# A change to a kernel

A Trainium2 kernel in Tile. Each change is traced through the code before it is run; then its result is given, and at the end why.

## The inputs

The reference program's inputs, by name, type and shape:

~~~text
L0_attn_x: float32 [16, 512, 128]
L0_attn_Wq: float32 [128, 128]
L0_attn_bq: float32 [128]
L0_attn_Wk: float32 [128, 128]
L0_attn_bk: float32 [128]
L0_attn_Wv: float32 [128, 128]
L0_attn_bv: float32 [128]
L0_attn_Wo: float32 [128, 128]
L0_attn_bo: float32 [128]
L0_ffn_gate_w: float32 [8, 128]
L0_ffn_w1: float32 [8, 512, 128]
L0_ffn_w2: float32 [8, 128, 512]
L0_ffn_w3: float32 [8, 512, 128]
~~~

## The kernel

This version passes the check below. Parts that the changes do not touch are left out, as marked.

~~~python
import math
from contextlib import ExitStack
import concourse.bass as bass
import concourse.tile as tile
from concourse import mybir
from concourse._compat import with_exitstack
from concourse.masks import make_identity
F32 = mybir.dt.float32
F32R = mybir.dt.float32r
BF16 = mybir.dt.bfloat16
AF = mybir.ActivationFunctionType
ALU = mybir.AluOpType
AX = mybir.AxisListType
P = 128
NHEADS = 16
DK = 8
NG = 4
# ... lines 18 to 24 stand in the diff
LN_EPS = 1e-5
DEN_MIN = 1e-9
JITTER2 = 0.02
@with_exitstack
def post_ln_layer(
    ctx: ExitStack,
    tc: tile.TileContext,
    x: bass.AP,
    wqT: bass.AP,
    bq: bass.AP,
    wkT: bass.AP,
    bk: bass.AP,
    wvT: bass.AP,
    bv: bass.AP,
    woT: bass.AP,
    bo: bass.AP,
    gateT: bass.AP,
    w1T: bass.AP,
    w2T: bass.AP,
    w3T: bass.AP,
    out: bass.AP,
):
    nc = tc.nc
    B, L, D = x.shape
    E, F = w1T.shape[1], w1T.shape[2]
    NT = L // P
    NFC = F // P
    SCALE = 1.0 / math.sqrt(DK)
    assert D == P and L == 512 and NT == 4
    const = ctx.enter_context(tc.tile_pool(name="const", bufs=1))
    work = ctx.enter_context(tc.tile_pool(name="work", bufs=2))
    small = ctx.enter_context(tc.tile_pool(name="small", bufs=2))
    ps = ctx.enter_context(tc.tile_pool(name="ps", bufs=1, space=bass.MemoryType.PSUM))
    group = ctx.enter_context(tc.tile_pool(name="group", bufs=3))
    dram = ctx.enter_context(tc.tile_pool(name="dram", bufs=2, space=bass.MemoryType.DRAM))
    banks = ps.tile([P, 8, 512], F32, name="banks")
    SCORES, MAXIMA, HIDDEN, ELSE, AV = 0, 2, 4, 6, 7
    freed = {k: 0 for k in range(AV)}
    held = []
    shared = [True]
    dealt = [0]
    def age(*ks):
        return min(dealt[0] - freed[k] if k in freed else -1 for k in ks)
    def take(k):
        del freed[k]
        return k
    def release(*ks):
        for k in ks:
            assert k not in freed
            freed[k] = dealt[0]
# ... lines 75 to 77 left out
        k = home
        return take(k), take(k + 1)
    def pair(ks):
        return banks[:, ks[0] : ks[1] + 1, :]
    def one(dtype=F32):
        def worth(k):
            return age(k, k ^ 1) - 800 if k < ELSE else min(age(k), 800)
        k = max((k for k in sorted(freed) if shared[0] or k >= ELSE), key=worth)
        held.append(take(k))
        bank = banks[:, k, :]
# ... lines 88 to 94 stand in the diff
        def __getattr__(self, name):
            op = getattr(nc.vector, name)
            def counted(*args, **kwargs):
                wide = max(a[:].free_size() for a in args if hasattr(a, "shape"))
                self.walked += wide + self.ISSUE
                return op(*args, **kwargs)
            return counted
    dve = Counted()
    def turned(out, src, identity):
        nc.tensor.transpose(out, src, identity)
        dealt[0] += P
    ident = const.tile([P, P], F32, name="ident")
    make_identity(nc, ident)
    xts = {}
    def load_x(b):
        xt = work.tile([P, NT, D], F32, tag="xt", name=f"xt{b}")
# ... lines 111 to 113 left out
    dense = const.tile([P, 4, D], F32, name="dense")
    for i, w in enumerate((wqT, wkT, wvT, woT)):
        nc.sync.dma_start(dense[:, i, :], w)
    gate = const.tile([P, E], F32, name="gate")
    nc.sync.dma_start(gate, gateT)
    bvb = const.tile([P, D], F32, name="bvb")
    nc.sync.dma_start(bvb, bv.partition_broadcast(P))
    bob = const.tile([P, D], F32, name="bob")
    nc.sync.dma_start(bob, bo.partition_broadcast(P))
    bqk = const.tile([P, 2], F32, name="bqk")
    for i, bias in enumerate((bq, bk)):
# ... lines 125 to 127 left out
    for i in range(NOPS):
        qts.append(const.tile([P, 2, L], F32R, name=f"qt{i}"))
        kts.append(const.tile([P, 2, L], F32R, name=f"kt{i}"))
        mts.append(const.tile([P, 2, L], BF16, name=f"mt{i}"))
    ones_b = const.tile([P, P], BF16, name="ones_b")
    nc.gpsimd.memset(ones_b, 1.0)
    ident_b = const.tile([P, P], BF16, name="ident_b")
    dve.tensor_copy(ident_b, ident)
    keymask = const.tile([P, 1], F32, name="keymask")
# ... lines 137 to 139 left out
    for i in range(2):
        va = const.tile([P, NT, NHEADS, HV], F32, name=f"vaug{i}")
        nc.gpsimd.memset(va, 0.0)
        nc.gpsimd.memset(va[:, :, :, 16:18], 2.0)
        dve.tensor_scalar(
            va[:, 0, :, 17:18], va[:, 0, :, 17:18], keymask, None, ALU.mult
        )
        vaugs.append(va)
    revidx = const.tile([P, E], F32, name="revidx")
    for e in range(E):
        dve.memset(revidx[:, e : e + 1], float(E - e))
    mhalf = const.tile([P, NT], F32, name="mhalf")
    dve.memset(mhalf, -0.5)
    WROW = 2 * F + NFC * D
    wcat = dram.tile([E * P, WROW], F32, name="wcat")
    def concat_weights(part):
# ... lines 156 to 167 stand in the diff
        before, before, pattern=[[1, P]], compare_op=ALU.is_gt, fill=0.0, base=0,
        channel_multiplier=-1,
    )
    zeros = const.tile([P, ZW], F32, name="zeros")
    nc.gpsimd.memset(zeros, 0.0)
    ones = const.tile([P, P], F32, name="ones")
    nc.gpsimd.memset(ones, 1.0)
    ones8 = const.tile([P, E], F32, name="ones8")
# ... lines 176 to 184 stand in the diff
    pidx_i = const.tile([P, 1], mybir.dt.int32, name="pidx_i")
# ... lines 186 to 204 stand in the diff
        mv = small.tile([P, NT, 2], F32, tag="lnmv", name=f"lnmv{tag}")
        for t in range(NT):
            dve.bn_stats(st[:, t, :], z[:, t, :])
            if t % 2 == 1:
                yield None
        for t in range(NT):
            dve.bn_aggr(mv[:, t, :], st[:, t, :])
        rs = small.tile([P, NT], F32, tag="lnrs", name=f"lnrs{tag}")
        dve.tensor_scalar_add(rs, mv[:, :, 1], LN_EPS)
        nc.gpsimd.tensor_tensor(rs, rs, mhalf, ALU.pow)
        yield REST
        yield None
        off = small.tile([P, NT], F32, tag="lnoff", name=f"lnoff{tag}")
        dve.scalar_tensor_tensor(off, mv[:, :, 0], -1.0, rs, ALU.mult, ALU.mult)
        for t in range(NT):
            nc.scalar.activation(
                dst[:, t, 0:D], z[:, t, :], AF.Identity, bias=off[:, t : t + 1],
                scale=rs[:, t : t + 1],
            )
    ONE = "one"
    PAIR = "pair"
    TURN = "turn"
    POOL = "pool"
# ... lines 228 to 231 left out
    def project(b):
        xt = xts[b]
        yield ONE
        pt = one()
# ... lines 236 to 239 left out
        qkrows[b] = [
            dram.tile([NHEADS, HR, L], F32, tag=f"{n}row", name=f"{n}row{b}") for n in "qk"
        ]
        for i, rows in enumerate(qkrows[b]):
# ... lines 244 to 246 left out
            hi = work.tile([P, L], F32R, tag=f"hi{i}", name=f"hi{i}_{b}", bufs=1)
            nc.scalar.activation(hi, qk, AF.Identity, bias=bqk[:, i : i + 1])
            lo = work.tile([P, L], F32R, tag=f"lo{i}", name=f"lo{i}_{b}", bufs=1)
# ... lines 250 to 254 left out
    def values(b):
        yield ONE
        xt, xT = xts.pop(b), xTs.pop(b)
        xb = work.tile([P, NT, D], F32, tag="xb", name=f"xb{b}", bufs=3)
        nc.gpsimd.tensor_tensor(
            xb, xt, bob.unsqueeze(1).to_broadcast([P, NT, D]), ALU.add
        )
        va = vaugs[b % 2]
        pv = one()
        for t in range(NT):
            mm(pv[:, t * D : (t + 1) * D], xT[:, t * P : (t + 1) * P], dense[:, 2, :])
        dve.tensor_tensor(
            va[:, :, :, 0:DK],
            pv.rearrange("p (t h d) -> p t h d", t=NT, d=DK),
            bvb.rearrange("p (h d) -> p h d", d=DK).unsqueeze(1).to_broadcast([P, NT, NHEADS, DK]),
            ALU.add,
        )
        nc.gpsimd.tensor_copy(va[:, 1:NT, :, DK : 2 * DK], va[:, 1:NT, :, 0:DK])
        dve.tensor_scalar(
            va[:, 0, :, DK : 2 * DK], va[:, 0, :, 0:DK], keymask, None, ALU.mult
        )
        xbs[b], vas[b] = xb, va
# ... lines 277 to 279 left out
        for o, rows in zip(operands(b, half), qkrows[b]):
# ... lines 281 to 284 left out
    def maxima(b, n):
        half, s, t, m = n // 16, n // 8 % 2, n // 2 % 4, 1 - n % 2
        qt, kt, _ = operands(b, half)
        if n % 16 == 0:
            nms[b, half] = small.tile([P, NT, 2, 4], F32, tag="nm", name=f"nm{b}_{half}")
        ks = take_pair(MAXIMA)
        pm = pair(ks)
        for u in range(2):
            at = slice(HR * (2 * m + u), HR * (2 * m + u + 1))
# ... lines 294 to 299 left out
        dve.tensor_reduce(nm, pair(ks), AX.X, ALU.max, negate=True)
# ... lines 301 to 327 left out
    def scores(b, n):
        g, c, m = n // 8, n // 2 % 4, n % 2
        qt, kt, mt = operands(b, g // 2)
        ks = take_pair(SCORES)
        pc = pair(ks)
        for first in (True, False):
            for u in range(2):
                at = HR * (2 * m + u)
# ... lines 336 to 351 left out
        nc.scalar.activation(ex, pair(ks), AF.Exp, scale=SCALE)
# ... lines 353 to 367 left out
    def after_attention(b, grp):
        at = work.tile([P, NT, D], F32, tag="turned", name=f"at{b}")
# ... lines 370 to 378 left out
        dve.scalar_tensor_tensor(
            heads[:, :, 17], heads[:, :, 16], DEN_MIN, heads[:, :, 17], ALU.mult, ALU.max
        )
        den = small.tile([P, n, 2], F32, tag="den", name=f"den{b}")
        dve.reciprocal(den, heads[:, :, 16:18])
        yield None
        both = work.tile([P, n, 2, DK], F32, tag="wide", name=f"both{b}")
        dve.tensor_tensor(
            both,
            heads[:, :, 0:16].rearrange("p h (s d) -> p h s d", d=DK),
            den.unsqueeze(3).to_broadcast([P, n, 2, DK]),
            ALU.mult,
        )
        nc.gpsimd.tensor_tensor(
            at.rearrange("p t (h d) -> p (t h) d", d=DK), both[:, :, 0, :], both[:, :, 1, :], ALU.add
# ... lines 394 to 397 left out
        pa = one()
        transposed(pa, [at[:, t, :] for t in range(NT)])
        aT = work.tile([P, L], F32, tag="turned", name=f"aT{b}")
        nc.scalar.copy(aT, pa)
        yield ONE
        pa = one()
        for t in range(NT):
            mm(pa[:, t * D : (t + 1) * D], aT[:, t * P : (t + 1) * P], dense[:, 3, :])
        z = work.tile([P, NT, D], F32, tag="z", name=f"z{b}", bufs=3)
        dve.tensor_tensor(
# ... lines 408 to 454 stand in the diff
        yield ONE
        pg = one()
        for t in range(NT):
            mm(pg[:, t * E : (t + 1) * E], x1T[:, t * P : (t + 1) * P], gate)
        lg = small.tile([P, 2, NT, E], F32, tag="lg", name=f"lg{b}")
        nc.scalar.copy(lg[:, 0, :, :], pg[:, 0 : NT * E].rearrange("p (t e) -> p t e", e=E))
        mx = small.tile([P, 2, NT], F32, tag="mx", name=f"mx{b}")
        oh = small.tile([P, 2, NT, E], F32, tag="oh", name=f"oh{b}")
        ix = small.tile([P, 2, NT], F32, tag="ix", name=f"ix{b}")
        wide = [P, NT, E]
        for s in range(2):
            yield None
            if s == 1:
                dve.scalar_tensor_tensor(
                    lg[:, 1, :, :], oh[:, 0, :, :], -BIG, lg[:, 0, :, :], ALU.mult, ALU.add
                )
            dve.tensor_reduce(mx[:, s, :], lg[:, s, :, :], AX.X, ALU.max)
            eq = small.tile(wide, F32, tag="eq", name=f"eq{b}_{s}")
            dve.tensor_tensor(
                eq, lg[:, s, :, :], mx[:, s, :].unsqueeze(2).to_broadcast(wide), ALU.is_equal
            )
            dve.tensor_tensor(eq, eq, revidx.unsqueeze(1).to_broadcast(wide), ALU.mult)
            dve.tensor_reduce(ix[:, s, :], eq, AX.X, ALU.max)
            dve.tensor_tensor(
# ... lines 479 to 485 stand in the diff
        )
        fac = small.tile([P, 2, NT, E], F32, tag="fac", name=f"fac{b}")
        for s in range(2):
            dve.tensor_tensor(
                fac[:, s, :, :], ab, mx[:, s, :].unsqueeze(2).to_broadcast(wide), ALU.max
            )
        yield None
        dif = small.tile([P, 2 * NT, E], F32, tag="dif", name=f"dif{b}")
        dve.tensor_tensor(
            dif,
            mx.rearrange("p s t -> p (s t)").unsqueeze(2).to_broadcast([P, 2 * NT, E]),
            lg.rearrange("p s t e -> p (s t) e"),
            ALU.subtract,
        )
        keep = small.tile([P, 2 * NT, E], F32, tag="keep", name=f"keep{b}")
        dve.scalar_tensor_tensor(
            keep, fac.rearrange("p s t e -> p (s t) e"), JITTER2, dif, ALU.mult, ALU.is_ge
        )
        ez = small.tile([P, 2 * NT, E], F32, tag="ez", name=f"ez{b}")
        nc.scalar.activation(ez, dif, AF.Exp, scale=-1.0)
        yield None
        dve.tensor_tensor(ez, ez, keep, ALU.mult)
        sm = small.tile([P, 2 * NT], F32, tag="sm", name=f"sm{b}")
        dve.tensor_reduce(sm, ez, AX.X, ALU.add)
        dve.reciprocal(sm, sm)
        dve.scalar_tensor_tensor(
            ez, oh.rearrange("p s t e -> p (s t) e"), 0.5,
            sm.unsqueeze(2).to_broadcast([P, 2 * NT, E]), ALU.mult, ALU.mult,
        )
        dve.tensor_reduce(
            grp.wts[:, i, :, :], ez.rearrange("p (s t) e -> p s t e", s=2), AX.X, ALU.add
# ... lines 517 to 523 left out
        mm(pk[:, 0:n], before, flat)
        mm(pk[:, n : 2 * n], ones, flat)
        pre = small.tile([P, 2, NT, E], F32, tag="pre", name=f"pre{b}")
        nc.scalar.copy(pre, pk[:, 0 : 2 * n].rearrange("p (s t e) -> p s t e", s=2, e=E))
        yield None
        rank = small.tile([P, NT + 1, E], F32, tag="rank", name=f"rank{b}")
        dve.tensor_copy(rank[:, 0, :], grp.count)
        for t in range(NT):
            dve.tensor_tensor(
                rank[:, t + 1, :], rank[:, t, :], pre[:, 1, t, :], ALU.add
            )
        grp.count = rank[:, NT, :]
        full = small.tile(wide, F32, tag="full", name=f"full{b}")
        dve.tensor_tensor(
            full, rank[:, 0:NT, :], pre[:, 0, :, :], ALU.add
        )
        yield None
        own = small.tile([P, 2, NT, E], F32, tag="own", name=f"own{b}")
        for s in range(2):
            dve.tensor_tensor(own[:, s, :, :], oh[:, s, :, :], full, ALU.mult)
        rk = small.tile([P, 2, NT], F32, tag="rk", name=f"rk{b}")
        dve.tensor_reduce(rk, own, AX.X, ALU.add)
        slot = small.tile([P, 2, NT], F32, tag="slot", name=f"slot{b}")
        dve.tensor_scalar(
            slot, ix, -float(grp.cap), float(E * grp.cap), ALU.mult, ALU.add
        )
        sloti = small.tile([P, 2, NT], mybir.dt.int32, tag="sloti", name=f"sloti{b}")
        dve.tensor_tensor(sloti, slot, rk, ALU.add)
        for t in range(NT):
            for s in range(2):
# ... lines 554 to 731 stand in the diff
        n = P * NT * 2
        for _ in range(spare[0]):
            yield REST
        yt = work.tile([P, NT, 2, D], F32, tag="wide", name=f"yt{b}")
        nc.sync.dma_start(
            yt, grp.yd[i * n : (i + 1) * n, :].rearrange("(p t s) d -> p t s d", t=NT, s=2)
        )
        z = work.tile([P, NT, D], F32, tag="z", name=f"z2_{b}", bufs=3)
        nc.sync.dma_start(z.rearrange("p t d -> p (t d)"), grp.x1[i])
        for _ in range(spare[0]):
            yield REST
        yield None
        for t in range(NT):
            w = grp.wts[:, i, :, t : t + 1]
            dve.scalar_tensor_tensor(
                z[:, t, :], yt[:, t, 1, :], w[:, 0, :], z[:, t, :], ALU.mult, ALU.add
            )
            dve.scalar_tensor_tensor(
                z[:, t, :], yt[:, t, 0, :], w[:, 1, :], z[:, t, :], ALU.mult, ALU.add
            )
            if t % 2 == 1:
                yield None
        y = work.tile([P, NT, D], F32, tag="y", name=f"y{b}", bufs=1)
        yield from layernorm(y, z, f"f{b}")
        nc.scalar.dma_start(out[b].rearrange("(p t) d -> p t d", t=NT), y)
    ready, finishing, late = [], [], []
    spare = [3]
    UNITS = 32
    FULL = 2400
# ... lines 761 to 780 stand in the diff
            while held:
                release(held.pop())
            return self.need != "end"
    def start(turn, gen):
        begun.setdefault(turn, []).append(gen)
    def call(f, *args):
        yield None
        f(*args)
    for b in range(B):
        at = UNITS * b
        if b > 0:
            start(at - UNITS + 5, call(load_operands, b, 0))
            start(at - UNITS + 20, call(load_operands, b, 1))
            start(at - UNITS + 3, values(b))
        if b > 1:
            start(at - 2 * UNITS + 8, call(load_x, b))
            start(at - 2 * UNITS + 22, project(b))
# ... lines 798 to 806 stand in the diff
        for gen in (project(0),):
            gen = Steps(gen)
            while gen.more():
                pass
        for half in range(2):
            load_operands(0, half)
        turn, last_final, carry, served = -LEAD, -UNITS, 0, dve.walked
        before_turn = dealt[0]
        end = UNITS * B
        while turn < end + 2 or active or running or finishing or ready or late:
            b, n = divmod(turn, UNITS)
            now, ahead = 0 <= turn < end, turn + LEAD < end
            if turn == end + 2:
                release(AV)
            served = min(served + max(1900, (dealt[0] - before_turn) * 4 // 5 + 300), dve.walked)
            before_turn = dealt[0]
            shared[0] = turn >= end + 2 or all(gen.need == TURN for gen in running)
# ... lines 824 to 826 left out
            if ahead:
                pm = maxima(*divmod(turn + LEAD, UNITS))
            if now:
                exponentials(b, n, next(unit))
            if ahead:
                reduce_maxima(*pm)
                if (turn + LEAD) % 16 == 15:
                    gen = put_maxima((turn + LEAD) // UNITS, (turn + LEAD) % UNITS // 16)
                    active.insert(0, Steps(gen))
            while late:
                late.pop(0)()
            active.extend(Steps(gen) for gen in begun.pop(turn, []))
            if n == 2 and 0 < b <= B:
                g = next(g for g in range(len(GROUPS)) if b <= sum(GROUPS[: g + 1]))
                if g not in grps:
                    grps[g] = Group(g)
                active.append(Steps(after_attention(b - 1, grps[g]), urgent=b == sum(GROUPS[: g + 1])))
            if finishing and (turn - last_final >= UNITS - 10 or turn >= end):
                if sum(gen in active for gen in finals) < (2 if turn >= end else 1):
# ... lines 846 to 854 stand in the diff
            put = False
            for gen in order:
                if gen.need == POOL and put:
                    continue
                if gen.need == REST and turn >= end and running and dealt[0] < gen.rested:
                    continue
                if gen.last is None:
                    gen.last = turn
                free = dve.walked - served < FULL or turn >= end
                late_by = turn - gen.last - (1 if gen.urgent else PATIENCE)
                if gen.need in (ONE, NOW, POOL, REST) or free or late_by > 0:
                    put = put or gen.need == POOL
                    gen.last = turn
                    if not gen.more():
                        active.remove(gen)
            if n % 2 == 1 and 1 < turn <= end + 1:
                weighted(*divmod(turn - 3, UNITS))
            for gen in running:
                if gen.need == TURN:
                    gen.more()
            if running:
# ... lines 876 to 883 stand in the diff
            else:
                carry = 0
            while running and dealt[0] - before_turn < carry:
                gen, at = running[0], dealt[0]
                if gen.need == TURN:
                    break
                if gen.need == PAIR and (not shared[0] or len(freed) < 6):
                    while late:
# ... lines 892 to 898 stand in the diff
    with tc.manual_schedule(
        engines={
            mybir.EngineType.PE, mybir.EngineType.DVE, mybir.EngineType.Activation,
            mybir.EngineType.Pool, mybir.EngineType.SP,
        }
    ):
        everything()
def kernel(**inputs):
    import numpy as np
    import concourse.bacc as bacc
    from concourse.bass_utils import run_bass_kernel_spmd
# ... lines 910 to 913 left out
    E, F, D = g["L0_ffn_w1"].shape
    laid = {
# ... lines 916 to 922 left out
        "w2T": lay(g["L0_ffn_w2"].reshape(E, D, F // P, P), 3, 0, 2, 1),
# ... lines 924 to 927 left out
    for name, a in laid.items():
        arrays[f"in_{name}"] = a
        args.append(
            nc.dram_tensor(f"in_{name}", a.shape, mybir.dt.from_np(a.dtype), kind="ExternalInput").ap()
        )
    args.append(nc.dram_tensor("out_0", laid["x"].shape, F32, kind="ExternalOutput").ap())
# ... lines 934 to 937 left out
~~~

## The check

Each version is built for the chip and then run in the instruction-level simulator with its race detector on. The run must end, and the outputs must be finite and agree with the reference within bounds. A version can fail by a data race, a semaphore race, a deadlock, NaN or inf, wrong values, a read of memory that it has not written, or a refusal by the build. The simulator fills memory that was never written with NaN and refuses most reads of bytes that still belong to an earlier tile. Tile gives a tile its slot at its first write; tiles of one tag take their slots in the order in which the code first writes them, while other ready work may be reordered; a deadlock over slots is found when the kernel is built.

## Change 1, to the kernel above

~~~diff
--- before.py
+++ after.py
@@ -18,7 +18,7 @@
 HR = 32
 NPC = 3
 HV = 32
-GROUPS = (3, 4, 4, 3, 2)
+GROUPS = (7, 6, 3)
 SPG = max(GROUPS)
 BIG = 3.0e38
 LEAD = 20
@@ -88,7 +88,7 @@
         return bank if dtype == F32 else bank.bitcast(dtype)
     def mm(out, lhsT, rhs, start=True, stop=True):
         nc.tensor.matmul(out, lhsT, rhs, start=start, stop=stop)
-        dealt[0] += 2 * rhs.shape[-1]
+        dealt[0] += 2 * rhs.free_size()
     class Counted:
         ISSUE = 150
         walked = 0
@@ -156,12 +156,21 @@
         rows = wcat.rearrange("(e p) c -> p e c", p=P)
         w = (w1T, w3T, w2T.rearrange("p e c d -> p e (c d)"))[part]
         nc.sync.dma_start(rows[:, :, part * F : (part + 1) * F], w)
-    def tiles_of(cap):
-        return 2 * cap // P + E - 1
+    T = 2 * P
+    def full(n):
+        return max(0, 2 * L * n // T - E + 1)
+    def rounds_of(size):
+        rounds, done = {}, 0
+        for n in range(1, size):
+            if full(n) - done >= 4:
+                rounds[n] = full(n) - done
+                done = full(n)
+        rounds[size] = 2 * L * size // T + E - 1 - done
+        return rounds
     CAP = SPG * L
-    JT = CAP // P
-    KT = tiles_of(CAP)
-    ZW = 130
+    JT = CAP // T
+    KT = max(k for size in GROUPS for k in rounds_of(size).values())
+    ZW = 258
     before = const.tile([P, P], F32, name="before")
     nc.gpsimd.memset(before, 1.0)
     nc.gpsimd.affine_select(
@@ -176,9 +185,10 @@
     dve.memset(ones8, 1.0)
     zero8 = const.tile([P, E], F32, name="zero8")
     dve.memset(zero8, 0.0)
-    edge = const.tile([P, JT], F32, name="edge")
+    edges = const.tile([P, 2, JT], F32, name="edges")
     for j in range(JT):
-        dve.memset(edge[:, j : j + 1], float(j * P))
+        dve.memset(edges[:, 0, j : j + 1], float(j * T + T - 1))
+        dve.memset(edges[:, 1, j : j + 1], float(j * T))
     kidx = const.tile([P, KT], F32, name="kidx")
     for k in range(KT):
         dve.memset(kidx[:, k : k + 1], float(k))
@@ -186,19 +196,24 @@
     nc.gpsimd.iota(pidx_i, pattern=[[0, 1]], base=0, channel_multiplier=1)
     pidx = const.tile([P, 1], F32, name="pidx")
     dve.tensor_copy(pidx, pidx_i)
+    slots = const.tile([P, 2], F32, name="slots")
+    for u in range(2):
+        dve.tensor_scalar(slots[:, u : u + 1], pidx, 2.0, float(u), ALU.mult, ALU.add)
     def transposed(dst, src_tiles):
         for t, s in enumerate(src_tiles):
             turned(dst[:, t * P : (t + 1) * P], s, ident)
-    XW = D + 2
+    XW = D + 1
     YROWS = SPG * NT * P * 2
-    token = const.tile([P, SPG, NT], F32, name="token")
-    dve.tensor_scalar_mul(token[:, 0, 0:1], pidx, float(2 * NT))
+    token = const.tile([P, SPG, 2, NT], F32, name="token")
+    dve.tensor_scalar_mul(token[:, 0, 1, 0:1], pidx, float(2 * NT))
     for t in range(1, NT):
-        dve.tensor_scalar_add(token[:, 0, t : t + 1], token[:, 0, 0:1], float(2 * t))
+        dve.tensor_scalar_add(token[:, 0, 1, t : t + 1], token[:, 0, 1, 0:1], float(2 * t))
+    dve.tensor_scalar_add(token[:, 0, 0, :], token[:, 0, 1, :], 1.0)
     for i in range(1, SPG):
-        dve.tensor_scalar_add(token[:, i, :], token[:, 0, :], float(i * P * NT * 2))
-    nobody = const.tile([P, KT], F32, name="nobody")
-    dve.tensor_scalar(nobody, kidx, float(P), float(YROWS), ALU.mult, ALU.add)
+        dve.tensor_scalar_add(token[:, i, :, :], token[:, 0, :, :], float(i * P * NT * 2))
+    nobody = const.tile([P, KT, 2], F32, name="nobody")
+    for u in range(2):
+        dve.tensor_scalar(nobody[:, :, u], kidx, float(T), float(YROWS + u * P), ALU.mult, ALU.add)
     dve.tensor_scalar_add(nobody, nobody, pidx)
     def layernorm(dst, z, tag):
         st = small.tile([P, NT, 6], F32, tag="lnst", name=f"lnst{tag}")
@@ -408,47 +423,50 @@
             z, pa.rearrange("p (t d) -> p t d", d=D), xbs.pop(b), ALU.add
         )
         yield None
-        x1 = work.tile([P, NT, XW], F32, tag="x1", name=f"x1_{b}")
-        nc.gpsimd.tensor_copy(x1[:, :, D], token[:, b - grp.first, :])
-        yield from layernorm(x1, z, f"a{b}")
+        x1 = work.tile([P, 2, NT, XW], F32, tag="x1", name=f"x1_{b}")
+        nc.gpsimd.tensor_copy(x1[:, :, :, D], token[:, b - grp.first, :, :])
+        yield from layernorm(x1[:, 0, :, :], z, f"a{b}")
         nc.scalar.dma_start(
-            grp.x1[b - grp.first].rearrange("p (t d) -> p t d", d=D), x1[:, :, 0:D]
+            grp.x1[b - grp.first].rearrange("p (t d) -> p t d", d=D), x1[:, 0, :, 0:D]
         )
         yield ONE
         px = one()
-        transposed(px, [x1[:, t, 0:D] for t in range(NT)])
+        transposed(px, [x1[:, 0, t, 0:D] for t in range(NT)])
         x1T = work.tile([P, L], F32, tag="turned", name=f"x1T{b}")
         nc.scalar.copy(x1T, px)
         yield from route(b, x1, x1T, grp)
-        if b == grp.first + grp.size - 1:
+        n = b - grp.first + 1
+        if n in grp.rounds:
             yield None
-            yield from plan(grp)
-            ready.append(grp)
+            rnd = Round(grp, n)
+            yield from plan(rnd)
+            ready.append(rnd)
     class Group:
         def __init__(self, g):
             self.g, self.size, self.first = g, GROUPS[g], sum(GROUPS[:g])
             self.cap = self.size * L
-            self.tiles = tiles_of(self.cap)
+            self.rounds = rounds_of(self.size)
             self.puts = f"puts{g}"
             self.gets = f"gets{g}"
             self.xg = xgs[g % 2][0 : E * self.cap, :]
-            self.yd = dram.tile([YROWS + tiles_of(CAP) * P, D], F32, tag="yd", name=f"yd{g}")
+            self.yd = dram.tile([YROWS + KT * T, D], F32, tag="yd", name=f"yd{g}")
             self.x1 = dram.tile([SPG, P, NT * D], F32, tag="x1d", name=f"x1d{g}", bufs=3)
             self.wts = group.tile([P, SPG, 2, NT], F32, tag="wts", name=f"wts{g}")
             self.count = zero8
+            self.done = zero8
+    class Round:
+        def __init__(self, grp, n):
+            self.grp, self.n, self.tiles, self.final = grp, n, grp.rounds[n], n == grp.size
+            self.name = f"{grp.g}_{n}"
             self.at = {}
             self.last = False
     xgs = []
     for i in range(2):
         xgs.append(dram.tile([E * CAP, XW], F32, name=f"xg{i}", bufs=1))
-    CLEARS = 8
-    def clear(i, part):
-        rows = E * CAP // CLEARS
-        wide = rows * XW // P
+    def clear(i, g, e):
+        at = e * GROUPS[g] * L
         nc.sync.dma_start(
-            xgs[i][part * rows : (part + 1) * rows, :]
-            .rearrange("(p r) d -> p (r d)", p=P).rearrange("p (n c) -> p n c", c=ZW),
-            zeros.unsqueeze(1).to_broadcast([P, wide // ZW, ZW]),
+            xgs[i][at : at + T, :].rearrange("(p r) d -> p (r d)", p=P), zeros[:, 0 : T // P * XW]
         )
     def route(b, x1, x1T, grp):
         i = b - grp.first
@@ -479,7 +497,7 @@
                 oh[:, s, :, :], eq, ix[:, s, :].unsqueeze(2).to_broadcast(wide), ALU.is_equal
             )
         yield None
-        nc.gpsimd.tensor_copy(x1[:, :, D + 1], ix[:, 0, :])
+        nc.gpsimd.tensor_copy(x1[:, 1, :, 0:D], x1[:, 0, :, 0:D])
         ab = small.tile(wide, F32, tag="ab", name=f"ab{b}")
         dve.scalar_tensor_tensor(
             ab, lg[:, 0, :, :], -1.0, lg[:, 0, :, :], ALU.mult, ALU.max
@@ -554,178 +572,210 @@
                 yield POOL
                 put = nc.gpsimd.indirect_dma_start(
                     out=grp.xg, out_offset=bass.IndirectOffsetOnAxis(ap=sloti[:, s, t : t + 1], axis=0),
-                    in_=x1[:, t, :], in_offset=None,
+                    in_=x1[:, s, t, :], in_offset=None,
                     bounds_check=E * grp.cap - 1, oob_is_err=True,
                 )
                 tc.declare_no_dep(put.ins, group=grp.puts, reason="rows of different tokens")
                 tc.add_to_no_dep_group(grp.puts, put.ins)
-    def plan(grp):
-        g, I32 = grp.g, mybir.dt.int32
-        JT, KT = grp.cap // P, grp.tiles
-        full = small.tile([P, E, JT], F32, tag="pl_full", name=f"pl_full{g}")
+                for n in grp.rounds:
+                    if n <= i:
+                        tc.add_to_no_dep_group(f"{grp.puts}_{n}", put.ins)
+    def plan(rnd):
+        grp, K, name, I32 = rnd.grp, rnd.tiles, rnd.name, mybir.dt.int32
+        JT = grp.cap // T
+        full = small.tile([P, E, JT], F32, tag="pl_full", name=f"pl_full{name}")
         dve.tensor_tensor(
             full, grp.count.unsqueeze(2).to_broadcast([P, E, JT]),
-            edge[:, 0:JT].unsqueeze(1).to_broadcast([P, E, JT]), ALU.is_gt,
-        )
-        num = small.tile([P, E], F32, tag="pl_num", name=f"pl_num{g}")
+            edges[:, int(rnd.final), 0:JT].unsqueeze(1).to_broadcast([P, E, JT]), ALU.is_gt,
+        )
+        num = small.tile([P, E], F32, tag="pl_num", name=f"pl_num{name}")
         dve.tensor_reduce(num, full, AX.X, ALU.add)
-        end = small.tile([P, E], F32, tag="pl_end", name=f"pl_end{g}")
+        dve.tensor_tensor(num, num, grp.done, ALU.subtract)
+        end = small.tile([P, E], F32, tag="pl_end", name=f"pl_end{name}")
         dve.tensor_tensor_scan(end, ones8, num, 0.0, ALU.mult, ALU.add)
         yield None
-        past = small.tile([P, KT, E], F32, tag="pl_past", name=f"pl_past{g}")
-        wide = [P, KT, E]
+        past = small.tile([P, K, E], F32, tag="pl_past", name=f"pl_past{name}", bufs=1)
+        wide = [P, K, E]
         dve.tensor_tensor(
-            past, kidx[:, 0:KT].unsqueeze(2).to_broadcast(wide), end.unsqueeze(1).to_broadcast(wide), ALU.is_ge
-        )
-        ek = small.tile([P, KT], F32, tag="pl_ek", name=f"pl_ek{g}")
+            past, kidx[:, 0:K].unsqueeze(2).to_broadcast(wide), end.unsqueeze(1).to_broadcast(wide), ALU.is_ge
+        )
+        ek = small.tile([P, K], F32, tag="pl_ek", name=f"pl_ek{name}")
         dve.tensor_reduce(ek, past, AX.X, ALU.add)
-        step = small.tile([P, E], F32, tag="pl_step", name=f"pl_step{g}")
-        dve.tensor_scalar_mul(step, grp.count, -1.0)
-        dve.tensor_tensor(step[:, 0 : E - 1], step[:, 0 : E - 1], grp.count[:, 1:E], ALU.add)
-        steps = small.tile([P, KT, E], F32, tag="pl_steps", name=f"pl_steps{g}", bufs=1)
-        dve.tensor_tensor(steps, past, step.unsqueeze(1).to_broadcast(wide), ALU.mult)
-        own = small.tile([P, KT], F32, tag="pl_own", name=f"pl_own{g}")
-        dve.tensor_reduce(own, steps, AX.X, ALU.add)
-        yield None
-        dve.tensor_tensor(past, past, num.unsqueeze(1).to_broadcast(wide), ALU.mult)
-        jk = small.tile([P, KT], F32, tag="pl_jk", name=f"pl_jk{g}")
-        dve.tensor_reduce(jk, past, AX.X, ALU.add)
-        dve.tensor_tensor(jk, kidx[:, 0:KT], jk, ALU.subtract)
-        dve.tensor_scalar_min(ek, ek, float(E - 1))
-        dve.tensor_scalar_min(jk, jk, float(JT - 1))
-        yield None
-        grp.rows = group.tile([P, 2 * KT], I32, tag="rows", name=f"rows{g}")
-        rows = grp.rows.rearrange("p (k s) -> p k s", s=2)
+        step = small.tile([P, E], F32, tag="pl_step", name=f"pl_step{name}")
+        steps = small.tile([P, K, E], F32, tag="pl_steps", name=f"pl_steps{name}", bufs=1)
+        def chosen(of, less, more, name):
+            dve.scalar_tensor_tensor(step, of, -1.0, less, ALU.mult, ALU.subtract)
+            dve.tensor_tensor(step[:, 0 : E - 1], step[:, 0 : E - 1], of[:, 1:E], ALU.add)
+            dve.tensor_tensor(steps, past, step.unsqueeze(1).to_broadcast(wide), ALU.mult)
+            out = small.tile([P, K], F32, tag=f"pl_{name}", name=f"pl_{name}{rnd.name}")
+            dve.tensor_reduce(out, steps, AX.X, ALU.add)
+            dve.scalar_tensor_tensor(out, out, of[:, 0:1], more, ALU.add, ALU.add)
+            return out
+        jk = chosen(grp.done, num, kidx[:, 0:K], "jk")
+        dve.tensor_scalar_mul(jk, jk, float(T))
+        yield None
+        rnd.rows = group.tile([P, 2 * K], I32, tag="rows", name=f"rows{name}", bufs=4)
+        rows = rnd.rows.rearrange("p (k s) -> p k s", s=2)
+        if not rnd.final:
+            dve.tensor_tensor(end, end, num, ALU.subtract)
+            dve.tensor_scalar(end, end, -1.0, float(K), ALU.mult, ALU.add)
+            dve.tensor_scalar_max(end, end, 0.0)
+            dve.tensor_tensor(end, end, num, ALU.min)
+            done = small.tile([P, E], F32, tag="pl_done", name=f"pl_done{name}")
+            dve.tensor_tensor(done, grp.done, end, ALU.add)
+            grp.done = done
+        else:
+            own = chosen(grp.count, zero8, zero8[:, 0:1].to_broadcast([P, K]), "own")
+            dve.tensor_scalar_min(ek, ek, float(E - 1))
+            first = small.tile([P, K], F32, tag="pl_first", name=f"pl_first{name}")
+            dve.tensor_scalar(first, own, -float(T), 0.0, ALU.add, ALU.max)
+            dve.tensor_tensor(first, first, jk, ALU.min)
+            yield None
+            dve.tensor_tensor(jk, jk, first, ALU.subtract)
+            dve.tensor_tensor(own, own, first, ALU.subtract)
+            rnd.mark = group.tile([P, 2, K, 2], F32, tag="mark", name=f"mark{name}", bufs=2)
+            for u in range(2):
+                at = slots[:, u : u + 1]
+                dve.tensor_scalar(rnd.mark[:, 0, :, u], jk, at, None, ALU.is_le)
+                dve.scalar_tensor_tensor(
+                    rnd.mark[:, 0, :, u], own, at, rnd.mark[:, 0, :, u], ALU.is_gt, ALU.mult
+                )
+            mine, other = rnd.mark[:, 0, :, :], rnd.mark[:, 1, :, :]
+            dve.tensor_tensor(other, mine, nobody[:, 0:K, :], ALU.mult)
+            dve.tensor_tensor(other, nobody[:, 0:K, :], other, ALU.subtract)
+            jk = first
+        yield None
         dve.tensor_scalar_mul(rows[:, :, 0], ek, float(P))
-        dve.tensor_scalar_mul(jk, jk, float(P))
         dve.scalar_tensor_tensor(rows[:, :, 1], ek, float(grp.cap), jk, ALU.mult, ALU.add)
-        dve.tensor_scalar_add(jk, jk, pidx)
-        grp.mark = group.tile([P, 3, KT], F32, tag="mark", name=f"mark{g}")
-        dve.tensor_scalar(grp.mark[:, 0, :], ek, -1.0, float(E), ALU.mult, ALU.add)
-        dve.scalar_tensor_tensor(
-            grp.mark[:, 1, :], own, grp.count[:, 0:1], jk, ALU.add, ALU.is_gt
-        )
-        dve.tensor_tensor(grp.mark[:, 2, :], grp.mark[:, 1, :], nobody[:, 0:KT], ALU.mult)
-        dve.tensor_tensor(grp.mark[:, 2, :], nobody[:, 0:KT], grp.mark[:, 2, :], ALU.subtract)
     FETCHES = 4
-    def rows_of(grp, k):
+    def rows_of(rnd, k):
         if k % FETCHES == 0:
-            why = "plan() clamps both"
-            n = min(2 * FETCHES, 2 * (grp.tiles - k))
+            why = "plan() bounds both"
+            n = min(2 * FETCHES, 2 * (rnd.tiles - k))
             _, at = nc.values_load_multi_w_load_instructions(
-                grp.rows[0:1, 2 * k : 2 * k + n], engines=[mybir.EngineType.SP], min_val=0,
+                rnd.rows[0:1, 2 * k : 2 * k + n], engines=[mybir.EngineType.SP], min_val=0,
                 max_val=E * CAP, skip_runtime_bounds_check_because=why,
             )
-            grp.at[k // FETCHES] = [
+            rnd.at[k // FETCHES] = [
                 nc.s_assert_within(
-                    r, 0, (E * grp.cap - P) if i % 2 else (E - 1) * P,
+                    r, 0, (E * rnd.grp.cap - T) if i % 2 else (E - 1) * P,
                     skip_runtime_bounds_check_because=why,
                 )
                 for i, r in enumerate(at)
             ]
-        return grp.at[k // FETCHES][k % FETCHES * 2 : k % FETCHES * 2 + 2]
-    def fetch_tokens(grp, k):
-        xs = work.tile([P, XW], F32, tag="xs", name=f"xs{grp.g}_{k}", bufs=7)
-        nc.sync.dma_start(xs, grp.xg[bass.ds(rows_of(grp, k)[1], P), :])
+        return rnd.at[k // FETCHES][k % FETCHES * 2 : k % FETCHES * 2 + 2]
+    def fetch_tokens(rnd, k):
+        xs = work.tile([P, 2, XW], F32, tag="xs", name=f"xs{rnd.name}_{k}", bufs=5)
+        get = nc.sync.dma_start(
+            xs, rnd.grp.xg[bass.ds(rows_of(rnd, k)[1], T), :].rearrange("(p u) d -> p u d", u=2)
+        )
+        tc.declare_no_dep(
+            get.ins, group=f"{rnd.grp.puts}_{rnd.n}", reason="rows of tokens of later rounds"
+        )
+        tc.add_to_no_dep_group(rnd.grp.puts, get.ins)
         return xs
-    def fetch_weights(grp, k):
-        ws = work.tile([P, WROW], F32, tag="ws", name=f"ws{grp.g}_{k}", bufs=7)
-        at = grp.at[k // FETCHES][k % FETCHES * 2]
+    def fetch_weights(rnd, k):
+        ws = work.tile([P, WROW], F32, tag="ws", name=f"ws{rnd.name}_{k}", bufs=5)
+        at = rnd.at[k // FETCHES][k % FETCHES * 2]
         nc.sync.dma_start(ws, wcat[bass.ds(at, P), :])
         return ws
-    def experts(grp):
-        g, KT = grp.g, grp.tiles
-        wss, xss, xsTs, hTs, tos, puts = {}, {}, {}, {}, {}, []
-        def up(k, s, ks):
-            for c in range(NFC):
-                if c == NFC // 2:
-                    yield None
-                f = s * F + c * P
-                mm(banks[:, ks[s], c * P : (c + 1) * P], wss[k][:, f : f + P], xsTs[k])
-        def activate(k, ks):
-            th = work.tile([P, 512], F32, tag="th", name=f"th{g}_{k}", bufs=2)
+    def experts(rnd):
+        grp, K, name = rnd.grp, rnd.tiles, rnd.name
+        wss, xss, yxs, hTs, tos, puts = {}, {}, {}, {}, {}, []
+        def up(k, q, s, ks):
+            for c in range(2):
+                f = s * F + (2 * q + c) * P
+                mm(
+                    banks[:, ks[s], c * T : (c + 1) * T].rearrange("p (u t) -> p u t", u=2),
+                    wss[k][:, f : f + P], yxs[k][:, :, 1, :],
+                )
+        def activate(i, ks):
+            th = work.tile([P, 512], F32, tag="th", name=f"th{name}_{i}", bufs=2)
             nc.scalar.activation(th, banks[:, ks[0], :], AF.Tanh, scale=0.5)
-            hT = work.tile([P, 512], F32, tag="hT", name=f"hT{g}_{k}", bufs=3)
+            hT = work.tile([P, 512], F32, tag="hT", name=f"hT{name}_{i}", bufs=5)
             def before():
                 dve.scalar_tensor_tensor(th, th, 1.0, banks[:, ks[0], :], ALU.add, ALU.mult)
                 release(ks[0])
             def beside():
                 dve.tensor_tensor(hT, th, banks[:, ks[1], :], ALU.mult)
                 release(ks[1])
-                hTs[k] = hT
+                hTs[i] = hT
             late.append(before)
             return beside
-        def down_and_turn(j, k):
-            pt = one()
-            yx = work.tile([P, 2, D], F32, tag="yx", name=f"yx{g}_{k}", bufs=5)
-            lo, hi = 0 if j >= 0 else 1, 2 if k < KT else 1
-            if k < KT:
-                xs = xss.pop(k)
-                turned(pt[:, D : 2 * D], xs[:, 0:D], ident)
-                xsTs[k] = yx[:, 1, :]
-                to = small.tile([P, 1], F32, tag="to", name=f"to{g}_{k}", bufs=6)
-                mark = grp.mark[:, :, k : k + 1]
-                nc.gpsimd.tensor_scalar(
-                    to, xs[:, D + 1 : D + 2], mark[:, 0, :], xs[:, D : D + 1],
-                    ALU.is_equal, ALU.add,
-                )
-                tos[k] = small.tile([P, 1], mybir.dt.int32, tag="toi", name=f"toi{g}_{k}", bufs=8)
-                nc.gpsimd.tensor_scalar(
-                    tos[k], to, mark[:, 1, :], mark[:, 2, :], ALU.mult, ALU.add
-                )
+        def down_and_turn(k, u):
+            j, pt = k - 3, one()
+            if u == 0:
+                yxs[k] = work.tile([P, 2, 2, D], F32, tag="yx", name=f"yx{name}_{k}", bufs=4)
+            lo, hi = 0 if j >= 0 else 1, 2 if k < K else 1
+            if k < K:
+                xs = xss[k] if u == 0 else xss.pop(k)
+                turned(pt[:, D : 2 * D], xs[:, u, 0:D], ident)
+                if u == 0:
+                    tos[k] = small.tile([P, 2], mybir.dt.int32, tag="toi", name=f"toi{name}_{k}", bufs=7)
+                    if not rnd.final:
+                        nc.gpsimd.tensor_copy(tos[k], xs[:, :, D])
+                if rnd.final:
+                    nc.gpsimd.tensor_scalar(
+                        tos[k][:, u : u + 1], xs[:, u, D : D + 1], rnd.mark[:, 0, k, u : u + 1],
+                        rnd.mark[:, 1, k, u : u + 1], ALU.mult, ALU.add,
+                    )
             if j >= 0:
-                while j not in hTs:
+                while 2 * j + 1 not in hTs:
                     late.pop(0)()
-                ws, hT = wss.pop(j), hTs.pop(j)
                 for c in range(NFC):
+                    at = c % 2 * T + u * P
                     mm(
-                        pt[:, 0:D], hT[:, c * P : (c + 1) * P],
-                        ws[:, 2 * F + c * D : 2 * F + (c + 1) * D],
+                        pt[:, 0:D], hTs[2 * j + c // 2][:, at : at + P],
+                        wss[j][:, 2 * F + c * D : 2 * F + (c + 1) * D],
                         start=(c == 0), stop=(c == NFC - 1),
                     )
             nc.scalar.copy(
-                yx[:, lo:hi, :], pt[:, lo * D : hi * D].rearrange("p (s d) -> p s d", d=D)
+                yxs[k][:, u, lo:hi, :], pt[:, lo * D : hi * D].rearrange("p (s d) -> p s d", d=D)
             )
             if j >= 0:
-                puts.append((yx, tos.pop(j)))
+                puts.append((yxs[k][:, u, 0, :], tos[j][:, u : u + 1]))
+                if u == 1:
+                    del wss[j], hTs[2 * j], hTs[2 * j + 1], tos[j]
         def put_results():
-            yx, to = puts.pop(0)
+            y, to = puts.pop(0)
             put = nc.gpsimd.indirect_dma_start(
                 out=grp.yd, out_offset=bass.IndirectOffsetOnAxis(ap=to, axis=0),
-                in_=yx[:, 0, :], in_offset=None,
-                bounds_check=YROWS + tiles_of(CAP) * P - 1, oob_is_err=True,
+                in_=y, in_offset=None, bounds_check=YROWS + KT * T - 1, oob_is_err=True,
             )
             tc.declare_no_dep(put.ins, group=grp.gets, reason="rows of different slots")
             tc.add_to_no_dep_group(grp.gets, put.ins)
-        for k in range(TOKENS):
-            xss[k] = fetch_tokens(grp, k)
+        for k in range(min(TOKENS, K)):
+            xss[k] = fetch_tokens(rnd, k)
             if k < AHEAD:
-                wss[k] = fetch_weights(grp, k)
+                wss[k] = fetch_weights(rnd, k)
         for _ in range(WAIT):
             yield TURN
-        for k in range(2):
+        for k, u in ((0, 0), (0, 1), (1, 0)):
             yield ONE
-            down_and_turn(-1, k)
-        for k in range(KT + 2):
-            grp.last = k >= KT - 2
-            if k < KT:
+            down_and_turn(k, u)
+        for i in range(2 * K + 3):
+            k, q = divmod(i, 2)
+            rnd.last = k >= K
+            if k < K:
                 yield PAIR
                 ks = take_pair(HIDDEN)
-                yield from up(k, 0, ks)
-                beside = activate(k, ks)
-            if k > 1 or k + 2 < KT:
+                up(k, q, 0, ks)
+                beside = activate(i, ks)
+            turn = (k + 2, 0) if q else (k + 1, 1)
+            if turn[0] < K or turn[0] >= 3:
                 yield ONE
                 while puts:
                     put_results()
-                down_and_turn(k - 2, k + 2)
-            if k < KT:
+                down_and_turn(*turn)
+            if k < K:
                 yield None
-                yield from up(k, 1, ks)
+                up(k, q, 1, ks)
                 late.append(beside)
-                if k + TOKENS < KT:
-                    xss[k + TOKENS] = fetch_tokens(grp, k + TOKENS)
-                if k + AHEAD < KT:
-                    wss[k + AHEAD] = fetch_weights(grp, k + AHEAD)
+                if q == 1:
+                    if k + TOKENS < K:
+                        xss[k + TOKENS] = fetch_tokens(rnd, k + TOKENS)
+                    if k + AHEAD < K:
+                        wss[k + AHEAD] = fetch_weights(rnd, k + AHEAD)
         put_results()
     def finish(grp, i):
         b = grp.first + i
@@ -761,20 +811,21 @@
     PATIENCE = 3
     WAIT = 4
     AHEAD = 3
-    TOKENS = 5
-    PAUSE = 2400
+    TOKENS = 4
+    PAUSE = 3600
     CHAIN = 42
     BASE = 1450
-    TILE = 12 * 2 * P + P
+    TILE = 8 * 2 * T + 8 * 2 * P + 2 * P
+    READY = [sum(GROUPS[:g]) + n for g, size in enumerate(GROUPS) for n in rounds_of(size)]
     grps, active, begun, finals, running = {}, [], {}, [], []
     class Steps:
         def __init__(self, gen, urgent=False):
             self.gen, self.urgent, self.last = gen, urgent, None
             self.more()
-        def of(self, grp):
-            self.grp, self.left = grp, grp.tiles * TILE
-            after = grp.first + grp.size + (GROUPS[grp.g + 1] if grp.g + 1 < len(GROUPS) else 0)
-            self.until = UNITS * after + CHAIN + WAIT - 2
+        def of(self, rnd):
+            self.rnd, self.left = rnd, rnd.tiles * TILE
+            after = [n for n in READY if n > rnd.grp.first + rnd.n]
+            self.until = UNITS * min(after, default=B) + CHAIN + WAIT - 2
             return self
         def more(self):
             self.need, self.rested = next(self.gen, "end"), dealt[0] + PAUSE
@@ -798,9 +849,9 @@
     start(-LEAD + 1, call(load_x, 1))
     start(-LEAD + 4, project(1))
     start(-LEAD + 8, values(0))
-    for part in range(CLEARS):
-        start(-8 + 5 * part, call(clear, 0, part))
-        start(UNITS + 8 + 4 * part, call(clear, 1, part))
+    for e in range(E):
+        for g in range(len(GROUPS)):
+            start((UNITS + 8 if g % 2 else -8) + 4 * e + g, call(clear, g % 2, g, e))
     for part in range(3):
         start(UNITS - 8 + 4 * part, call(concat_weights, part))
     def everything():
@@ -846,9 +897,9 @@
                     finals.append(Steps(finishing.pop(0)))
                     active.append(finals[-1])
                     last_final = turn
-            if ready and all(gen.grp.last for gen in running) and len(running) < 2:
-                grp = ready.pop(0)
-                running.append(Steps(experts(grp)).of(grp))
+            if ready and all(gen.rnd.last for gen in running) and len(running) < 2:
+                rnd = ready.pop(0)
+                running.append(Steps(experts(rnd)).of(rnd))
             gen = next((gen for gen in active if gen.need == ONE), None)
             order = [gen] if gen else []
             order += [gen for gen in active if gen.need != ONE]
@@ -876,8 +927,8 @@
                 gen = running[0]
                 goal = gen.left / max(gen.until - turn, 1)
                 if turn >= end:
-                    goal = TILE // 2
-                    spare[0] = 1 if gen.grp.g < len(GROUPS) - 1 or finishing else 0
+                    goal = TILE // 4
+                    spare[0] = 1 if gen.rnd.grp.g < len(GROUPS) - 1 or finishing else 0
                 elif turn < end:
                     goal += BASE
                 carry += goal
@@ -892,7 +943,9 @@
                         late.pop(0)()
                 if not gen.more():
                     running.pop(0)
-                    finishing.extend(finish(gen.grp, i) for i in range(gen.grp.size))
+                    if gen.rnd.final:
+                        grp = gen.rnd.grp
+                        finishing.extend(finish(grp, i) for i in range(grp.size))
                 gen.left -= dealt[0] - at
             carry = max(-600, min(600, carry - dealt[0] + before_turn))
             turn += 1
~~~

### Trace

1. Hunks in order.
- GROUPS becomes (7, 6, 3), so SPG = 7.
- `mm` counts `rhs.free_size()`.
- T = 256; `rounds_of`, JT, KT and ZW = 258 are new.
- `edges`, `slots`, `token` and `nobody` get new shapes; XW = D+1 = 129.
- `x1` is [P,2,NT,XW], one copy per choice s.
- `Round` is split from `Group`; `clear` zeroes 256 rows per expert.
- `route` copies x1 and puts row s; no-dep groups are added per round.
- `plan` uses `done` and overlapping last tiles.
- Fetches: xs and ws bufs are 5. `experts` runs half tiles: hT 5, yx 4, toi 7, HIDDEN pair per i.
- The driver gets new pacing, clear times, and `finish` only after a final round.

2. Rounds. E = 8 is taken, from the name `zero8` used with E. full(n) = max(0, 4n-7). Size 7: n=3 gives 5, n=4, 5, 6 give 4 each, and the final gives 28+7-17 = 18. Size 6: 5, 4, 4, then 18. Size 3: full(2) = 1, so a single final of 19. KT = 19. Can an early round lack K full tiles? Eight experts leave at most 8·255 rows over, so the floors sum to at least 4n-7; `done` holds exactly the earlier sums, because `end` becomes min(max(K-before,0),num). Supply suffices, hence ek ≤ 7 without the clamp. The final's ceilings sum to at most 4n+7, which matches.

3. `chosen`. step[i] = of[i+1]-of[i]-less[i]; summed over past experts, plus of[0], it gives of[e] minus the `less` of earlier ones. With `done`, `num` and k, this is done[e]+k-end[e-1], the tile number. For a tile beyond the end, step[E-1] = -of-less gives jk = k-total and own = 0. Then first = min(max(0-256,0), jk) = 0 and the row is (E-1)·cap. The mark is 0, because own > slot fails, so the row index is `nobody`: 7168+256k+128u+p, below YROWS+KT·T. In bounds and unique.

4. Is unwritten xg read, now that only 256 rows per expert are cleared? With own ≥ 256, first = min(own-256, jk), so the last tile ends at own and every row has been put. With own < 256, first = 0 and the tile lies in the cleared rows. Repeated rows have slot < jk-first, and `is_le` masks them. Expert bases differ by group: `at = e * GROUPS[g] * L`, and g=2 on xgs[0] has its own clears (turns -6 to 22). Group 0's puts begin after turn 34, so those clears wipe nothing. Later stale rows of group 0 are finite and masked. NaN is excluded.

5. Ordering of gets and puts on xg. A get of round n declares no dependence on `{puts}_{n}`, which holds puts with `n <= i`, i being zero-based: exactly batches after the round. Puts of i < n stay ordered before it. Later puts skip the get because it joins `grp.puts`. Do these overlap in bytes? An early round fetches only full tiles counted by then, and later ranks land beyond the count. For the final, no i reaches size, so the get keeps every put. Group 2's puts declare only `puts2`, so they still follow group 0's gets. Disjoint or ordered.

6. Tokens. token[:,0,1,:] is 2NT·p+2t and s=0 has one more. `finish` multiplies `yt[:, t, 1, :]` by w[:, 0], the s=0 weight. Consistent. x1[:,1,:,0:D] is filled by `nc.gpsimd.tensor_copy` before the puts, and column D for both s earlier.

7. `experts`, K=5. The prologue turns (0,0), (0,1), (1,0). i=0: up(0) reads both halves of yx0, then turn (1,1). i=1: turn (2,0). i=2: up(1) reads yx1, whose halves were both turned. i=3: turn (3,0) does down j=0, u=0, needing hT 0 and 1; `late.pop` supplies hT1 if needed. The last i = 2K+2 = 12 gives turn (7,1), j=4, u=1. Every j and u occurs once, and the last put comes from the closing `put_results()`.

8. Slots.
- ws: at the end of iteration k, k-1..k+3 are live, five; k-2's last read was turn (k+1,1) at i=2k, already issued.
- A new round starts only when `rnd.last` (k ≥ K): old K-2 and K-1 plus three new make five.
- xs: at most k+2, k+3, k+4, and four at a start when the old ones are consumed; five suffice.
- hT: at i=2k+2 five are live and the next reuses 2k-2, read before it.
- yx: k reuses k-4, whose put goes out at i=2k-9 and whose last read, by `up`, is at i=2k-7, before the allocation at 2k-3.
- toi: about five of seven.

`run` order helps: `gen = running[0]` finishes the old round first, so a new round's tiles do not overtake it.

9. Could rows (4) or mark (2) wait on code issued later? Rounds come at batches 3, 4, 5, 6, 7, 10, 11, 12, 13, 16; `until` paces each to end near the next, so a lag of four is not indicated. The third mark belongs to the final of batch 16, after group 0's work. No slot cycle found.

10. PSUM. `up` writes two 256-column single matmuls into one 512-column bank, as separate start/stop groups in order. In `down_and_turn` the transpose precedes the accumulation in the same bank, so its clearing of bits does not interrupt the group; the PSUM page of the Trainium skill says `first_mm` clears the bank × quadrant. Releases follow the two vector reads. `take_pair`'s body is left out; nothing printed shows it refusing.

11. Legality. GpSimd touches only SBUF tiles in `tos`, with [P,1] float scalars. `rhs.free_size()` meets the raw tile `gate`; tiles here already answer `rearrange` and `unsqueeze`, so forwarding is likely though the builder is not visible. Space: ws falls by 2·6144 = 12288 bytes if F = 512, while x1 (+4096), hT (+4096), yx (+3072), xs (+1520) and small constants nearly balance it; past and steps shrink from 39 tiles to 19. Any growth is small.

12. Weighing: no fault is certain on any schedule. The riskiest access is the unordered get beside later puts, closed by `if n <= i:` together with the full-tile test on `edges[:, 0]`. Residual doubt sits in slot timing and `free_size`. Forecast: it passes.

Verdict before the run: it passes the check (chance of passing: 73 in 100).

### Result

The version passed the check.

## Why change 1 passed

A near version deadlocked:

~~~text
DeadlockException: Deadlock detected!
Tile x1_14_12468 (needed by I-12469, InstTensorCopy from kernel.py::427) is waiting for a slot of tag 'x1' of pool 'work' (bufs=1); all of that tag's slots are held by x1_13_11628.
Tile xs1_6_12_12783 (needed by I-12801, InstDMACopy from kernel.py::669) is waiting for a slot of tag 'xs' of pool 'work' (bufs=5); all of that tag's slots are held by xs1_6_10_12588, xs1_6_11_12692, xs1_6_7_12227, xs1_6_8_12346, xs1_6_9_12494.
If the tiles on a line above must be live at the same time, raise bufs= for their tag or give some of them another tag.
  line 987, in kernel: with tile.TileContext(nc) as tc:
~~~

From that version to this one:

~~~diff
--- before.py
+++ after.py
@@ -424,5 +424,5 @@
         )
         yield None
-        x1 = work.tile([P, 2, NT, XW], F32, tag="x1", name=f"x1_{b}", bufs=1)
+        x1 = work.tile([P, 2, NT, XW], F32, tag="x1", name=f"x1_{b}")
         nc.gpsimd.tensor_copy(x1[:, :, :, D], token[:, b - grp.first, :, :])
         yield from layernorm(x1[:, 0, :, :], z, f"a{b}")
@@ -676,5 +676,5 @@
         return xs
     def fetch_weights(rnd, k):
-        ws = work.tile([P, WROW], F32, tag="ws", name=f"ws{rnd.name}_{k}", bufs=6)
+        ws = work.tile([P, WROW], F32, tag="ws", name=f"ws{rnd.name}_{k}", bufs=5)
         at = rnd.at[k // FETCHES][k % FETCHES * 2]
         nc.sync.dma_start(ws, wcat[bass.ds(at, P), :])
@@ -756,5 +756,5 @@
         for i in range(2 * K + 3):
             k, q = divmod(i, 2)
-            rnd.last = k >= K - 1
+            rnd.last = k >= K
             if k < K:
                 yield PAIR
~~~

The place most easily broken is the slot count of `x1`. Change 1 makes the tile [P, 2, NT, XW], and batch b's eight puts read `in_=x1[:, s, t, :]` only at the end of `route`, one per `yield POOL`. Batches follow each other every `UNITS = 32` turns, and a batch that lags can still have puts untraced when the next batch writes its `x1`.

The line that holds is `x1 = work.tile([P, 2, NT, XW], F32, tag="x1", name=f"x1_{b}")`: it takes `bufs=2` from `work`.

The near version had `bufs=1`. Its message has I-12469, the tensor copy that first writes `x1_14_12468`, waiting on `x1_13_11628`. That copy is a Pool instruction under `tc.manual_schedule`. Likely, puts of `x1_13` stand behind it on Pool, and so do the Pool `tos` instructions that read `xs`. This would leave `xs1_6_7` to `xs1_6_11` held and `xs1_6_12` waiting, a consequence rather than a second shortage. The message does not name the holding readers.

The deciding rule is in the check and the message: a tile gets its slot at its first write, and when all of its tag's slots are held, that first write waits until an earlier tile frees one. The near version also had `ws` at `bufs=6` and `rnd.last = k >= K - 1`; the message names neither.

On a chip. No chip run of this version is shown, and a pass in the simulator leaves that open.

The trace in hindsight. The forecast was right, but the trace never counted the slots of `x1`, the tag the near version starved. Step 8 counts ws, xs, hT, yx and toi; step 9 asks about rows and mark and says "No slot cycle found". Steps 1 and 6 follow the shape and contents of `x1`; its storage appears only as space in step 11.

Recounted: final rounds of 18, 18 and 19; `ws` falls by 2·6144 = 12288 bytes if F = 512, and the additions 4096 + 4096 + 3072 + 1520 make 12784; five ws are live, and by the printed order, counted from the first write, four hT and four toi, where step 8 says five hT and about five toi.

Step 2 assumed E = 8, step 11 assumed F = 512 and guessed at `free_size` on `gate`, and step 10 rested on the left-out body of `take_pair`. The pass settles, for this build and run, the doubts over `free_size`, `take_pair` and slot timing.

To carry over. When a change enlarges a tile whose last readers are issued late on an in-order queue, count that tag's slots against the next tile's first write on the same queue, as well as the slots of the tags in the new loop.
